# A change to a kernel

A Trainium2 kernel in raw Bass. Each change is traced through the code before it is run; then its result is given, and at the end why.

## The inputs

From the reference program:

~~~python
kernel_name = 'mk_macaron_d2_jaxref_r8_d14b69'
~~~

The reference program's inputs, by name, type and shape:

~~~text
L0_attn_x: float32 [32, 256, 128]
L0_attn_ln_g: float32 [128]
L0_attn_ln_b: float32 [128]
L0_attn_W_h: float32 [128, 512]
L0_attn_b_h: float32 [512]
L0_attn_W_qk: float32 [128, 128]
L0_attn_b_qk: float32 [128]
L0_attn_os_gamma: float32 [4, 128]
L0_attn_os_beta: float32 [4, 128]
L0_attn_rel_emb: float32 [32, 1]
L0_attn_W_out: float32 [256, 128]
L0_attn_b_out: float32 [128]
L0_ffn_w1: float32 [512, 128]
L0_ffn_b1: float32 [512]
L0_ffn_w2: float32 [128, 512]
L0_ffn_b2: float32 [128]
L1_attn_Wq: float32 [128, 1024]
L1_attn_Wk: float32 [128, 1024]
L1_attn_Wv: float32 [128, 1024]
L1_attn_Wg: float32 [128, 1024]
L1_attn_bg: float32 [1024]
L1_attn_Wo: float32 [1024, 128]
L1_ffn_router_w: float32 [128, 8]
L1_ffn_router_b: float32 [8]
L1_ffn_w_c_fc: float32 [8, 128, 512]
L1_ffn_b_c_fc: float32 [8, 1, 512]
L1_ffn_w_gate: float32 [8, 128, 512]
L1_ffn_b_gate: float32 [8, 1, 512]
L1_ffn_w_c_proj: float32 [8, 512, 128]
L1_ffn_b_c_proj: float32 [8, 1, 128]
~~~

## The kernel

This version passes the check below. Parts that the changes do not touch are left out, as marked.

~~~python
from contextlib import ExitStack
import numpy as np
import concourse.bass as bass
from concourse import mybir
F32 = mybir.dt.float32
BF16 = mybir.dt.bfloat16
U32 = mybir.dt.uint32
ALU = mybir.AluOpType
ACT = mybir.ActivationFunctionType
AX = mybir.AxisListType
P = 128
BATCHES, SEQ, DIM = 32, 256, 128
TILES = SEQ // P
SPARE = 5
X_TILES = (BATCHES + SPARE) * TILES
EPS = 1e-5
FFN_HID = 512
FC = FFN_HID // P
GROUP = 32
HID = 256
EC = HID // P
BUCKETS = 32
HEADS, DIM_HEAD = 16, 64
INNER = HEADS * DIM_HEAD
PAIRS = INNER // P
EXPERTS, TOP_K = 8, 2
CAP = int(1.2 * TOP_K * SEQ // EXPERTS)
MOE_HID = 512
MC = MOE_HID // P
QUAD = 4
SLOTS = QUAD * CAP
OFF_BLOCK = -1e30
ROOT_GUESS = 1597463007.0
NEWTON = 3
PIECES = 1 + NEWTON
AHEAD = 56
AHEAD_ATTENTION = 44
X_PART = 16
KNOWN = 2
LANDED = 4
class Signal:
    def __init__(self, core, name, per=1, credit=0):
        self.sem = core.sem(name)
        self.per, self.credit = per, credit * per
    def at(self, b, lag=0, j=None):
        j = self.per - 1 if j is None else j
        return b * self.per + (lag * self.per + j + 1 + self.credit)
class Core:
    def __init__(self, nc, ctx):
        self.nc, self.ctx, self.stage = nc, ctx, "all"
        self.whole = ctx
        self.taken, self.spent = [], []
    def sb(self, name, shape, dt=F32):
        return self.ctx.enter_context(self.nc.sbuf_tensor(f"{self.stage}_{name}", shape, dt))
    def banks(self, n=8):
        return [self.ctx.enter_context(self.nc.psum_tensor(f"{self.stage}_bank{i}", [P, 512], F32))
                for i in range(n)]
    def dma_sem(self, name):
        return self.whole.enter_context(self.nc.semaphore(f"{self.stage}_{name}"))
    def sem(self, name):
        s = self.ctx.enter_context(self.nc.semaphore(f"{self.stage}_{name}"))
        self.taken.append(s.num)
        return s
    def leave(self, outer):
        self.ctx, nums, self.taken = outer, sorted(self.taken), []
        self.spent = []
        for n in nums:
            if self.spent and self.spent[-1].stop == n:
                self.spent[-1] = range(self.spent[-1].start, n + 1)
            else:
                self.spent.append(range(n, n + 1))
# ... lines 72 to 95 left out
            def _(sp):
                sp.dma_start(k.ident[:, :], d["ident"]).then_inc(w_in, 16)
                sp.dma_start(w1[:, :, :], d["w1"].rearrange("(c p) d -> p c d", p=P)).then_inc(w_in, 16)
                sp.dma_start(w2[:, 0, :], d["w2"]).then_inc(w_in, 16)
                for i in range(KNOWN):
                    sp.dma_start(k.x[:, X_PART * i:X_PART * (i + 1), :], xv[:, X_PART * i:X_PART * (i + 1), :]).then_inc(k.x_in[i], 16)
            @block.gpsimd
            def _(pool):
                nc.gpsimd.memset(k.zeros[:, :], 0.0).then_inc(prepared, 1)
                nc.gpsimd.iota(k.slot_ids[:, :], [[1, EXPERTS * CAP]], base=1, channel_multiplier=0,
                               allow_small_or_imprecise_dtypes=True).then_inc(prepared, 1)
                nc.gpsimd.iota(k.batch_row[:, :, :].rearrange("p (b t) h -> p b (t h)", t=TILES), [[CAP, BATCHES], [0, TILES * TOP_K]], base=-1,
                               channel_multiplier=0, allow_small_or_imprecise_dtypes=True).then_inc(prepared, 1)
# ... lines 109 to 121 left out
            def _(pe):
                for i in range(2):
                    pe.wait_ge(bin_ready, i + 1)
                    for c in range(FC):
                        last = nc.tensor.transpose(bank[i][:, c * P:(c + 1) * P], bin_w[:, i, c * P:(c + 1) * P], k.ident[:, :])
                    last.then_inc(wt_ps, 1)
            @block.vector
            def _(dve):
                def link(ins):
                    chain.link(dve, ins)
# ... lines 132 to 151 left out
    def __init__(self, k, name):
        self.sem, self.n = k.sem(name), 0
    def link(self, dve, ins):
        self.n += 1
        ins.then_inc(self.sem, 1)
        dve.wait_ge(self.sem, self.n)
class Norm:
    def __init__(self, k, i):
        self.k, self.roots = k, 1
        self.mean = k.sb(f"mean{i}", [P, X_TILES])
        self.var = k.sb(f"var{i}", [P, 2, X_TILES])
        self.tmp = k.sb(f"norm_tmp{i}", [P, 2, X_TILES])
        self.r = k.sb(f"rstd{i}", [P, 2, X_TILES])
        self.rstd, self.rstd2 = self.r[:, 0, :], self.r[:, 1, :]
# ... lines 166 to 179 left out
    def newton(self, dve, chain, lo, hi):
        nc, c, n = self.k.nc, slice(lo, hi), self.roots
        tmp, v, r = self.tmp[:, 0:n, c], self.var[:, 0:n, c], self.r[:, 0:n, c]
        chain.link(dve, nc.vector.scalar_tensor_tensor(tmp, r, -0.5, r, ALU.mult, ALU.mult))
        chain.link(dve, nc.vector.tensor_tensor(tmp, tmp, v, ALU.mult))
        chain.link(dve, nc.vector.scalar_tensor_tensor(r, tmp, 1.5, r, ALU.add, ALU.mult))
    def columns(self, dve, chain, lo, hi):
        self.moments(dve, chain, lo, hi)
        for _ in range(NEWTON):
            self.newton(dve, chain, lo, hi)
    def piece(self, dve, chain, lo, hi, n):
        if n == 0:
            self.moments(dve, chain, lo, hi)
        else:
            self.newton(dve, chain, lo, hi)
    def apply(self, dst, b, lag, t, rstd=None):
        i = b * TILES + (lag * TILES + t)
        r = self.rstd if rstd is None else rstd
        nc = self.k.nc
        return nc.vector.tensor_scalar(dst, self.k.x[:, i, :], self.mean[:, i:i + 1] if isinstance(i, int) else self.mean[:, bass.ds(i, 1)],
                                       r[:, i:i + 1] if isinstance(i, int) else r[:, bass.ds(i, 1)], ALU.subtract, ALU.mult)
def x_of(k, b, lag=0, n=TILES):
    i = b * TILES + lag * TILES
    return k.x[:, i:i + n, :] if isinstance(i, int) else k.x[:, bass.ds(i, n), :]
def stats_of(k, b, t):
    return k.nc.vector.bn_stats(k.stats[:, b * TILES + t, :], k.x[:, b * TILES + t, :])
# ... lines 206 to 221 left out
def weights_less_last_row(k, pool, last_row, done):
    nc = k.nc
    pool.wait_ge(k.last_row_in, 16)
    nc.gpsimd.tensor_tensor(k.wv1[:, :, 0:DIM_HEAD], k.wv[:, :].rearrange("p (h d) -> p h d", d=DIM_HEAD),
                            last_row[:, :].rearrange("p (h d) -> p h d", d=DIM_HEAD), ALU.subtract).then_inc(done, 1)
    nc.gpsimd.tensor_copy(k.wv1[:, :, DIM_HEAD:], k.ident[:, None, P - 1:P].broadcast_to([P, HEADS, 1])).then_inc(done, 1)
    pool.wait_ge(done, 2)
class RouteAhead:
    TKE = TOP_K * EXPERTS
    def __init__(self, k, batches, norm, steps, tiles, experts, ps, rows, room=None):
        self.k, self.nc, self.batches, self.norm, self.rows = k, k.nc, batches, norm, rows
        self.first, self.every, self.lags = steps
        self.tiles, self.experts = tiles, experts
        self.xT_bank, self.logits_bank, self.counts_bank, self.sent = ps
        if room is None:
            self.xn = k.sb("route_xn", [P, TILES, DIM])[:, :, :]
            self.rest = k.sb("route_rest", [P, TILES, DIM])[:, :, :]
            self.xT = k.sb("route_xT", [P, TILES, DIM])[:, :, :]
        else:
            self.xn, self.rest, self.xT = room
        self.hots = 1 if room is not None else 2
        self.parts = k.sb("route_parts", [P, 2, 3, TILES, DIM], BF16)
        self.hot = k.sb("route_hot", [P, self.hots, TILES, EXPERTS * CAP], BF16)
        self.logits = k.sb("route_logits", [P, TILES, EXPERTS])
        self.top = k.sb("route_top", [P, TILES, 8])
        self.top_at = k.sb("route_top_at", [P, TILES, 8], U32)
        self.top_atf = k.sb("route_top_atf", [P, TILES, TOP_K])
        self.mask = k.sb("route_mask", [P, TILES, TOP_K, EXPERTS], BF16)
        self.masked = k.sb("route_masked", [P, TILES, TOP_K, EXPERTS])
        self.pos = k.sb("route_pos", [P, TILES, TOP_K])
        self.base = k.sb("route_row_base", [P, TILES, TOP_K])
        self.over = k.sb("route_over", [P, TILES, TOP_K])
        self.slot = k.sb("route_slot", [P, TILES, TOP_K])
        self.xn_ready = k.sem("route_xn_ready")
        self.step = k.sem("route_split_step")
        self.split_done = k.sem("route_parts_ready")
        self.xT_ps = k.sem("route_xT_in_psum")
        self.xT_sb = k.sem("route_xT_ready")
        self.logits_ps = k.sem("route_logits_in_psum")
        self.logits_sb = k.sem("route_logits_read")
        self.counts_sb = k.sem("route_counts_read")
        self.chain = Chain(k, "route_chain")
        self.chosen = k.sem("route_chosen")
        self.mask_sb = k.sem("route_mask_ready")
        self.count_ps = k.sem("route_count_in_psum")
        self.routed = k.sem("route_slots_ready")
        self.hot_first = k.sem("route_first_choice_hot")
        self.hot_sb = k.sem("route_hot_ready")
        self.sent_ps = k.sem("route_sent_in_psum")
        self.sent_sb = k.sem("route_rows_ready")
    def at(self, what, turn):
        n = turn - self.first - self.lags[what]
        return n // self.every if n >= 0 and n % self.every == 0 and n // self.every < self.batches else None
    def last_turn(self):
        return self.first + self.every * (self.batches - 1) + max(self.lags.values())
# ... lines 277 to 361 left out
    def banks_read(self, pe, turn):
        for what, done, per, g in [("copy0", self.xT_sb, 1, 0), ("choose", self.logits_sb, 1, 0), ("assign", self.counts_sb, 1, 0),
                                   ("land0", self.sent_sb, 2, 0), ("land1", self.sent_sb, 2, 1)]:
            n = self.at(what, turn)
            if n is not None:
                pe.wait_ge(done, per * n + g + 1)
# ... lines 368 to 381 left out
        def link(ins):
            self.chain.link(dve, ins)
# ... lines 384 to 482 left out
                def bias(b):
                    pool.wait_ge(xn_ready.sem, xn_ready.at(b))
                    nc.gpsimd.tensor_tensor(x_of(k, b), x_of(k, b), k.b2_half[:, None, :].broadcast_to([P, TILES, DIM]),
                                            ALU.add).then_inc(biased.sem, 1)
# ... lines 487 to 497 left out
                def normalise(b, lag, par):
                    dve.wait_ge(xT_ps.sem, xT_ps.at(b, lag - 2))
                    for t in range(TILES):
                        last = norm.apply(xn[:, par, t, :], b, lag, t)
                    last.then_inc(xn_ready.sem, 1)
                def split_rest(b, lag, par):
                    dve.wait_ge(high_sb.sem, high_sb.at(b, lag))
                    if route and b + lag:
                        dve.wait_ge(xT_sb.sem, xT_sb.at(b, lag - 1))
                    nc.vector.tensor_tensor(rest[:, :], bank[4][:, 0:SEQ], parts[:, par, 0, :], ALU.subtract).then_inc(rest_sb.sem, 1)
                def low_part(b, lag, par):
                    dve.wait_ge(mid_sb.sem, mid_sb.at(b, lag))
                    nc.vector.tensor_tensor(parts[:, par, 2, :], rest[:, :], parts[:, par, 1, :], ALU.subtract).then_inc(xT_sb.sem, 1)
                def add_out(b):
                    dve.wait_ge(o_ps.sem, o_ps.at(b))
                    if route:
                        dve.wait_ge(biased.sem, biased.at(b))
                    nc.vector.scalar_tensor_tensor(x_of(k, b), bank[5][:, 0:SEQ].rearrange("p (t d) -> p t d", t=TILES), 0.5,
                                                   x_of(k, b), ALU.mult, ALU.add).then_inc(summed.sem, 1)
# ... lines 517 to 587 left out
                def transpose(b, lag, par):
                    pe.wait_ge(xn_ready.sem, xn_ready.at(b, lag))
                    pe.wait_ge(rest_sb.sem, rest_sb.at(b, lag - 1))
                    for t in range(TILES):
                        last = nc.tensor.transpose(bank[4][:, t * P:(t + 1) * P], xn[:, par, t, :], k.ident[:, :])
                    last.then_inc(xT_ps.sem, 1)
# ... lines 594 to 634 left out
                def high_part(b, lag, par):
                    act.wait_ge(xT_ps.sem, xT_ps.at(b, lag))
                    if not (isinstance(b, int) and lag < 2):
                        act.wait_ge(h_ps.sem, h_ps.at(b, lag - 2))
                    nc.scalar.copy(parts[:, par, 0, :], bank[4][:, 0:SEQ]).then_inc(high_sb.sem, 1)
                def middle_part(b, lag, par):
                    act.wait_ge(rest_sb.sem, rest_sb.at(b, lag))
                    nc.scalar.copy(parts[:, par, 1, :], rest[:, :]).then_inc(mid_sb.sem, 1)
# ... lines 643 to 680 left out
def gau_stage(k, name):
    nc = k.nc
    with ExitStack() as ctx:
# ... lines 684 to 706 left out
        QK, V, GATE, KV, T, OUT, SIM, LQ = range(8)
# ... lines 708 to 737 left out
            def _(sp):
                for spent in k.spent:
                    sp.sem_clear(spent)
                flat = k.rows_out.rearrange("(p n) d -> p (n d)", p=P).rearrange("p (m w) -> p m w", w=512)
                sp.dma_start(flat, k.zeros[:, None, :].broadcast_to([P, ROWS * DIM // P // 512, 512])).then_inc(k.zeroed, 16)
# ... lines 743 to 746 left out
                def transpose_z(b, lag):
                    pe.wait_ge(z_ready.sem, z_ready.at(b, lag))
                    pe.wait_ge(nT_sb.sem, nT_sb.at(b, lag - 1))
                    pe.wait_ge(lk_sb.sem, lk_sb.at(b, lag - 1))
                    for t in range(TILES):
                        last = nc.tensor.transpose(bank[T][:, t * P:(t + 1) * P], z[:, t, :], k.ident[:, :])
                    last.then_inc(z_ps.sem, 1)
                def project_qk(b, lag):
                    pe.wait_ge(nT_sb.sem, nT_sb.at(b, lag))
                    pe.wait_ge(qk_sb.sem, qk_sb.at(b, lag - 1))
                    nc.tensor.matmul(bank[QK][:, 0:SEQ], k.w_qk[:, :], nT[:, :], start=True, stop=True).then_inc(qk_ps.sem, 1)
                def project_v(b, lag):
                    pe.wait_ge(v_biased.sem, v_biased.at(b, lag - 1))
                    for t in range(TILES):
                        last = nc.tensor.matmul(bank[V][:, t * HID:(t + 1) * HID], nT[:, t * P:(t + 1) * P],
                                                k.w_h[:, 0:HID], start=True, stop=True)
                    last.then_inc(v_ps.sem, 1)
                def project_gate(b, lag):
                    pe.wait_ge(gate_sb.sem, gate_sb.at(b, lag - 1))
                    for c in range(EC):
                        last = nc.tensor.matmul(bank[GATE][:, c * SEQ:(c + 1) * SEQ], k.w_h[:, HID + c * P:HID + (c + 1) * P],
                                                nT[:, :], start=True, stop=True)
                    last.then_inc(gate_ps.sem, 1)
                def transpose_lin_k(b, lag):
                    pe.wait_ge(lk_head.sem, lk_head.at(b, lag))
                    pe.wait_ge(lk_sb.sem, lk_sb.at(b, lag - 1))
                    pe.wait_ge(nT_sb.sem, nT_sb.at(b, lag))
                    for t in range(TILES):
                        last = nc.tensor.transpose(bank[T][:, SEQ + t * P:SEQ + (t + 1) * P], lin_kT[:, t * P:(t + 1) * P], k.ident[:, :])
                    last.then_inc(lk_ps.sem, 1)
                def similarity(b, lag):
                    pe.wait_ge(q_head.sem, q_head.at(b, lag, 0))
                    pe.wait_ge(qk_head.sem, qk_head.at(b, lag))
                    pe.wait_ge(sim_biased.sem, sim_biased.at(b, lag - 1))
                    for t in range(TILES):
                        s = slice(t * P, (t + 1) * P)
                        last = nc.tensor.matmul(bank[SIM][:, s], quad_kT[:, s], quad_qT[:, s], start=True, stop=True)
                    last.then_inc(sim_ps.sem, 1)
                def keys_values(b, par):
                    pe.wait_ge(lk_sb.sem, lk_sb.at(b))
                    pe.wait_ge(v_sb.sem, v_sb.at(b))
                    pe.wait_ge(kv_sb.sem, kv_sb.at(b, -1))
                    for t in range(TILES):
                        last = nc.tensor.matmul(bank[KV][:, 0:HID], lin_k[:, par, t, :], v[:, par, t, :], start=(t == 0), stop=(t == 1))
                    last.then_inc(kv_ps.sem, 1)
# ... lines 792 to 842 left out
                def silu_qk(b, lag):
                    act.wait_ge(qk_ps.sem, qk_ps.at(b, lag))
                    act.wait_ge(lk_head.sem, lk_head.at(b, lag - 1))
                    act.wait_ge(q_head.sem, q_head.at(b, lag - 1))
                    act.wait_ge(qk_head.sem, qk_head.at(b, lag - 1))
                    nc.scalar.activation(qkT[:, :], bank[QK][:, 0:SEQ], ACT.Silu, bias=k.b_qk[:, :]).then_inc(qk_sb.sem, 1)
                def quadratic_key(b, lag):
                    act.wait_ge(qk_sb.sem, qk_sb.at(b, lag))
                    act.wait_ge(sim_ps.sem, sim_ps.at(b, lag - 1))
                    nc.scalar.activation(quad_kT[:, :], qkT[:, :], ACT.Identity, bias=k.os_beta[:, 2:3],
                                         scale=k.os_gamma[:, 2:3]).then_inc(qk_head.sem, 1)
                def silu_v(b, lag, par):
                    act.wait_ge(v_biased.sem, v_biased.at(b, lag))
                    act.wait_ge(lq_ps.sem, lq_ps.at(b, lag - 2))
                    nc.scalar.activation(v[:, par, :, :], v_pre[:, :, :], ACT.Silu).then_inc(v_sb.sem, 1)
                def copy_kv(b):
                    act.wait_ge(kv_ps.sem, kv_ps.at(b))
                    act.wait_ge(lq_ps.sem, lq_ps.at(b, -1))
                    nc.scalar.activation(kv[:, :], bank[KV][:, 0:HID], ACT.Copy, scale=1.0 / SEQ).then_inc(kv_sb.sem, 1)
# ... lines 862 to 869 left out
                def copy_lin_k(b, lag, par, first=False):
                    act.wait_ge(lk_ps.sem, lk_ps.at(b, lag))
                    if not first:
                        act.wait_ge(kv_ps.sem, kv_ps.at(b, lag - 2))
                    nc.scalar.copy(lin_k[:, par, :, :], bank[T][:, SEQ:2 * SEQ].rearrange("p (t d) -> p t d", t=TILES)).then_inc(lk_sb.sem, 1)
                def copy_nT(b, lag, first=False):
                    act.wait_ge(z_ps.sem, z_ps.at(b, lag))
                    if not first:
                        act.wait_ge(gate_ps.sem, gate_ps.at(b, lag - 1))
                    nc.scalar.activation(nT[:, :], bank[T][:, 0:SEQ], ACT.Identity, bias=k.ln_b[:, :], scale=k.ln_g[:, :]).then_inc(nT_sb.sem, 1)
# ... lines 880 to 905 left out
                def hold_wait():
                    pool.nop(nofuse=True)
                def square(b, lag, par):
                    pool.wait_ge(sim_biased.sem, sim_biased.at(b, lag))
                    pool.wait_ge(lq_ps.sem, lq_ps.at(b, lag - 2))
                    hold_wait()
                    nc.gpsimd.tensor_scalar(relu[:, :, :], sim[:, :, :], 0.0, None, ALU.max).then_inc(relu_sb.sem, 1)
                    pool.wait_ge(relu_sb.sem, relu_sb.at(b, lag))
                    nc.gpsimd.tensor_tensor(attnT[:, par, :, :], relu[:, :, :], relu[:, :, :], ALU.mult).then_inc(attn_sb.sem, 1)
# ... lines 915 to 923 left out
                def residual_scales(lo, hi, at):
                    nc.vector.tensor_scalar(grow[:, lo:hi], norm.rstd[:, lo:hi], 1.0, None, ALU.add).then_inc(scales, 1)
                    nc.vector.scalar_tensor_tensor(shift[:, lo:hi], norm.mean[:, lo:hi], -1.0, norm.rstd[:, lo:hi], ALU.mult, ALU.mult).then_inc(scales, 1)
                    dve.wait_ge(scales, at)
                def column(v, i):
                    return v[:, i:i + 1] if isinstance(i, int) else v[:, bass.ds(i, 1)]
                def x_tile(i):
                    return k.x[:, i, :]
                def normalise(b, lag):
                    dve.wait_ge(z_ps.sem, z_ps.at(b, lag - 1))
                    for t in range(TILES):
                        last = norm.apply(z[:, t, :], b, lag, t, norm.rstd2)
                    last.then_inc(z_ready.sem, 1)
                def residual(b):
                    dve.wait_ge(z_ready.sem, z_ready.at(b))
                    for t in range(TILES):
                        i = b * TILES + t
                        nc.vector.scalar_tensor_tensor(x_tile(i), x_tile(i), column(grow, i), k.b_out[:, :],
                                                       ALU.mult, ALU.add).then_inc(spread.sem, 1)
                def split_heads(b, lag, par):
                    dve.wait_ge(qk_sb.sem, qk_sb.at(b, lag))
                    for h, dst, was_read, back, done in ((3, lin_kT[:, :], lk_ps, 1, lk_head), (0, quad_qT[:, :], sim_ps, 1, q_head),
                                                         (1, lin_qT[:, par, :], lq_ps, 2, q_head)):
                        dve.wait_ge(was_read.sem, was_read.at(b, lag - back))
                        nc.vector.tensor_scalar(dst, qkT[:, :], k.os_gamma[:, h:h + 1], k.os_beta[:, h:h + 1],
                                                ALU.mult, ALU.add).then_inc(done.sem, 1)
                def bias_v(b, lag):
                    dve.wait_ge(v_ps.sem, v_ps.at(b, lag))
                    dve.wait_ge(v_sb.sem, v_sb.at(b, lag - 1))
                    nc.vector.tensor_tensor(v_pre[:, :, :], bank[V][:, :].rearrange("p (t e) -> p t e", t=TILES),
                                            k.b_v[:, None, :].broadcast_to([P, TILES, HID]), ALU.add).then_inc(v_biased.sem, 1)
                def gate_result(b, par):
                    dve.wait_ge(lq_ps.sem, lq_ps.at(b))
                    dve.wait_ge(gate_sb.sem, gate_sb.at(b))
                    dve.wait_ge(out_ps.sem, out_ps.at(b, -1))
                    nc.vector.tensor_tensor(gatedT[:, :, :], bank[LQ][:, :].rearrange("p (c n) -> p c n", c=EC),
                                            gateT[:, par, :, :], ALU.mult).then_inc(gated.sem, 1)
                def attention(b, lag):
                    dve.wait_ge(sim_ps.sem, sim_ps.at(b, lag))
                    dve.wait_ge(attn_sb.sem, attn_sb.at(b, lag - 1))
                    nc.vector.scalar_tensor_tensor(sim[:, :, :], bank[SIM][:, 0:SEQ].rearrange("p (t n) -> p t n", t=TILES), 1.0 / GROUP,
                                                   k.pos_bias[:, None, :].broadcast_to([P, TILES, P]), ALU.mult, ALU.add).then_inc(sim_biased.sem, 1)
# ... lines 966 to 1010 left out
def lin_stage(k, name, route):
    nc = k.nc
    UNITS, HU, OUTS, HALVES = 4, 512, 2 * TILES * 2, 2
    DH1 = DIM_HEAD + 1
    SCALE = float(DIM_HEAD) ** -0.5
    with ExitStack() as ctx:
# ... lines 1017 to 1064 left out
            def _(sp):
                for spent in k.spent:
                    sp.sem_clear(spent)
# ... lines 1068 to 1071 left out
                def transpose_x(b, lag):
                    pe.wait_ge(xn_ready.sem, xn_ready.at(b, lag))
                    pe.wait_ge(oT_sb.sem, oT_sb.at(b, lag - 2, 3))
                    for t in range(TILES):
                        last = nc.tensor.transpose(bank[7][:, t * P:(t + 1) * P], xn[:, t, :], k.ident[:, :])
                    last.then_inc(xT_ps.sem, 1)
                def K(b, lag, j):
                    if j == 0:
                        pe.wait_ge(xT_sb.sem, xT_sb.at(b, lag))
                    pe.wait_ge(g_sb.sem, g_sb.at(b, lag - 1, (j + 2) % UNITS))
                    nc.tensor.matmul(bank[j][:, :], xT[:, j // 2 * P:(j // 2 + 1) * P], k.wk[:, j % 2 * HU:(j % 2 + 1) * HU],
                                     start=True, stop=True).then_inc(k_ps.sem, 1)
# ... lines 1084 to 1101 left out
                def G(b, lag, j):
                    pe.wait_ge(q_sb.sem, q_sb.at(b, lag, j))
                    for i in range(2):
                        c = 2 * j + i
                        last = nc.tensor.matmul(bank[(j + 2) % UNITS][:, i * SEQ:(i + 1) * SEQ], k.wg[:, c * P:(c + 1) * P], xT[:, :],
                                                start=True, stop=True)
                    last.then_inc(g_ps.sem, 1)
# ... lines 1109 to 1212 left out
                def copy_xT(b, lag, first=False):
                    act.wait_ge(xT_ps.sem, xT_ps.at(b, lag))
                    if not first:
                        act.wait_ge(g_ps.sem, g_ps.at(b, lag - 1))
                    nc.scalar.copy(xT[:, :], bank[7][:, 0:SEQ]).then_inc(xT_sb.sem, 1)
                def negative(b, lag, j, ps, negs, place):
                    act.wait_ge(ps.sem, ps.at(b, lag, j))
                    nc.scalar.activation(neg[:, j, :], bank[place][:, :], ACT.Relu, scale=-1.0).then_inc(negs.sem, 1)
                def exponential(b, lag, j, negs, exps):
                    act.wait_ge(negs.sem, negs.at(b, lag, j))
                    nc.scalar.activation(neg[:, j, :], neg[:, j, :], ACT.Exp, scale=-1.0).then_inc(exps.sem, 1)
                def copy_xk(b, lag, h):
                    if h == 0:
                        act.wait_ge(kv_ps.sem, kv_ps.at(b, lag - 1))
                    act.wait_ge(xk_ps.sem, xk_ps.at(b, lag, h))
                    nc.scalar.copy(xk[:, h, :], bank[h][:, :]).then_inc(xk_sb.sem, 1)
# ... lines 1229 to 1232 left out
                    for r in range(2):
                        s, e = slice(r * 64, r * 64 + 64), slice(r * DH1, (r + 1) * DH1)
                        last = nc.scalar.copy(kv[s, 4 * g:4 * g + 4, e],
                                              bank[4 + g][s, 0:4 * DH1].rearrange("p (i e) -> p i e", i=4))
                    last.then_inc(kv_sb.sem, 1)
                def gates(b, lag, j):
                    if j == 0:
                        act.wait_ge(oT_sb.sem, oT_sb.at(b, lag - 1))
                    act.wait_ge(g_ps.sem, g_ps.at(b, lag, j))
                    for i in range(2):
                        c = 2 * j + i
                        last = nc.scalar.activation(tanh[:, c, :], bank[(j + 2) % UNITS][:, i * SEQ:(i + 1) * SEQ], ACT.Tanh,
                                                    bias=k.bg_half[:, c:c + 1], scale=0.5)
                    last.then_inc(g_sb.sem, 1)
                def keys(b, lag, j):
                    negative(b, lag, j, k_ps, k_neg, j)
                def keys_exp(b, lag, j):
                    exponential(b, lag, j, k_neg, k_exp)
                def queries(b, lag):
                    for j in range(UNITS):
                        negative(b, lag, j, q_ps, q_neg, (j + 2) % UNITS)
                        if j:
                            exponential(b, lag, j - 1, q_neg, q_exp)
                    exponential(b, lag, UNITS - 1, q_neg, q_exp)
                copy_xT(0, 0, first=True)
                for j in range(UNITS):
                    keys(0, 0, j)
                    if j:
                        keys_exp(0, 0, j - 1)
                keys_exp(0, 0, UNITS - 1)
                for h in range(HALVES):
                    copy_xk(0, 0, h)
                queries(0, 0)
                act.wait_ge(ready, 2)
                for j in range(UNITS):
                    gates(0, 0, j)
                copy_kv(0, 0, 0)
                copy_kv(0, 0, 1)
                copy_xT(0, 1)
                def turn(b):
                    if isinstance(b, int):
                        routing.on_scalar(act, b)
                    keys(b, 1, 0)
                    keys_exp(b, 1, 0)
                    keys(b, 1, 1)
                    keys_exp(b, 1, 1)
                    keys(b, 1, 2)
                    keys_exp(b, 1, 2)
                    keys(b, 1, 3)
                    keys_exp(b, 1, 3)
                    negative(b, 1, 0, q_ps, q_neg, 2)
                    exponential(b, 1, 0, q_neg, q_exp)
                    copy_xk(b, 1, 0)
                    copy_xk(b, 1, 1)
                    for j in range(1, UNITS):
                        negative(b, 1, j, q_ps, q_neg, (j + 2) % UNITS)
                        exponential(b, 1, j, q_neg, q_exp)
                    gates(b, 1, 0)
                    gates(b, 1, 1)
                    copy_kv(b, 1, 0)
                    copy_kv(b, 1, 1)
                    gates(b, 1, 2)
                    gates(b, 1, 3)
                    copy_xT(b, 2)
                with act.Fori(0, LINEAR_FROM) as b:
                    turn(b)
                for b in range(LINEAR_FROM, BATCHES - 1):
                    turn(b)
                for b in range(BATCHES - 1, routing.last_turn() + 1):
                    routing.on_scalar(act, b)
            @block.gpsimd
            def _(pool):
                nc.gpsimd.memset(xn1[:, :, DIM - 1:], 1.0).then_inc(ready, 1)
                nc.gpsimd.memset(kv[:, :, :], 0.0).then_inc(ready, 1)
                pool.wait_ge(ready, 2)
                pool.sem_inc(xk_ps.sem, xk_ps.credit)
                def copy_rows(b):
                    pool.wait_ge(xn_ready.sem, xn_ready.at(b))
                    pool.nop(nofuse=True)
                    pool.wait_ge(xk_ps.sem, xk_ps.at(b, -1))
                    pool.nop(nofuse=True)
                    nc.gpsimd.tensor_copy(xn1[:, :, 0:DIM - 1], xn[:, :, 0:DIM - 1]).then_inc(xn1_ready.sem, 1)
                copy_rows(0)
                k.carried.gather(pool)
                with pool.Fori(1, LINEAR_FROM + 2) as b:
                    copy_rows(b)
                for b in range(LINEAR_FROM, BATCHES - 1):
                    if b + 2 < BATCHES:
                        copy_rows(b + 2)
                    routing.on_gpsimd(pool, b)
            @block.vector
            def _(dve):
                for s in (o_sb, oT_sb, summed):
                    dve.sem_inc(s.sem, s.credit)
                def normalise(b, lag):
                    dve.wait_ge(xT_ps.sem, xT_ps.at(b, lag - 1))
                    if not (isinstance(b, int) and b + lag == 0):
                        dve.wait_ge(xn1_ready.sem, xn1_ready.at(b, lag - 1))
                    for t in range(TILES):
                        last = norm.apply(xn[:, t, :], b, lag, t)
                    last.then_inc(xn_ready.sem, 1)
                def key_feature(b, lag, j):
                    if j == 0:
                        dve.wait_ge(xk_ps.sem, xk_ps.at(b, lag - 1))
                    dve.wait_ge(k_exp.sem, k_exp.at(b, lag, j))
                    nc.vector.scalar_tensor_tensor(k_feat[:, j // 2, j % 2 * HU:(j % 2 + 1) * HU], bank[j][:, :], 0.0, neg[:, j, :],
                                                   ALU.max, ALU.add).then_inc(k_sb.sem, 1)
                def query_feature(b, lag, j):
                    dve.wait_ge(o_ps.sem, o_ps.at(b, lag - 1, 2 * j + 1))
                    dve.wait_ge(q_exp.sem, q_exp.at(b, lag, j))
                    nc.vector.scalar_tensor_tensor(qT[:, 2 * j:2 * j + 2, :].rearrange("p c n -> p (c n)"), bank[(j + 2) % UNITS][:, :], 0.0, neg[:, j, :],
                                                   ALU.max, ALU.add).then_inc(q_sb.sem, 1)
                def divide(b, n):
                    u, t = n // 2, n % 2
                    ps = bank[4 + n % 2][:, 0:4 * DH1].rearrange("p (h e) -> p h e", e=DH1)
                    dve.wait_ge(o_ps.sem, o_ps.at(b, 0, n))
                    nc.vector.tensor_scalar(den[:, n % 2, :, None], ps[:, :, DIM_HEAD:], 1e-6, 2.0 / SCALE, ALU.max, ALU.mult).then_inc(den_done.sem, 1)
                    dve.wait_ge(den_done.sem, den_done.at(b, 0, 2 * n))
                    nc.vector.reciprocal(zinv[:, n % 2, :], den[:, n % 2, :]).then_inc(den_done.sem, 1)
                    dve.wait_ge(den_done.sem, den_done.at(b, 0, 2 * n + 1))
                    dve.wait_ge(oT_ps.sem, oT_ps.at(b, -1, u))
                    nc.vector.tensor_tensor(heads[:, t, u * 256:(u + 1) * 256].rearrange("p (h d) -> p h d", d=DIM_HEAD),
                                            ps[:, :, 0:DIM_HEAD], zinv[:, n % 2, :, None].broadcast_to([P, 4, DIM_HEAD]),
                                            ALU.mult).then_inc(o_sb.sem, 1)
                def gate(b, u):
                    dve.wait_ge(oT_ps.sem, oT_ps.at(b, 0, u))
                    dve.wait_ge(g_sb.sem, g_sb.at(b, 0, u))
                    dve.wait_ge(y_ps.sem, y_ps.at(b, -1))
                    nc.vector.scalar_tensor_tensor(gT[:, 2 * u:2 * u + 2, :], tanh[:, 2 * u:2 * u + 2, :], 1.0,
                                                   bank[6 + u % 2][:, :].rearrange("p (c n) -> p c n", c=2),
                                                   ALU.add, ALU.mult).then_inc(oT_sb.sem, 1)
                def update(b):
                    dve.wait_ge(y_ps.sem, y_ps.at(b))
                    nc.vector.tensor_tensor(x_of(k, b), bank[6][:, 0:SEQ].rearrange("p (t d) -> p t d", t=TILES), x_of(k, b),
                                            ALU.add).then_inc(summed.sem, 1)
                    dve.wait_ge(summed.sem, summed.at(b))
                    for t in range(TILES):
                        last = stats_of(k, b, t)
                    last.then_inc(stat.sem, 1)
                normalise(0, 0)
                normalise(0, 1)
                for j in range(UNITS):
                    key_feature(0, 0, j)
                for j in range(UNITS):
                    query_feature(0, 0, j)
                def turn(b):
                    routes = isinstance(b, int) and b >= LINEAR_FROM
                    normalise(b, 2)
                    divide(b, 0)
                    divide(b, 1)
                    if routes:
                        routing.read_psum(dve, b)
                    key_feature(b, 1, 0)
                    divide(b, 2)
                    key_feature(b, 1, 1)
                    divide(b, 3)
                    key_feature(b, 1, 2)
                    gate(b, 0)
                    key_feature(b, 1, 3)
                    divide(b, 4)
                    divide(b, 5)
                    if routes:
                        routing.on_vector(dve, b)
                    gate(b, 1)
                    divide(b, 6)
                    query_feature(b, 1, 0)
                    gate(b, 2)
                    divide(b, 7)
                    query_feature(b, 1, 1)
                    gate(b, 3)
                    query_feature(b, 1, 2)
                    query_feature(b, 1, 3)
                    update(b)
                for b, carried in enumerate(k.carried.batches):
                    turn(b)
                    k.carried.combine(dve, carried, late)
                norm.columns(dve, chain, AHEAD_ATTENTION, X_TILES)
                with dve.Fori(len(k.carried.batches), LINEAR_FROM) as b:
                    turn(b)
                dve.wait_ge(stat.sem, stat.at(route - 1))
                ahead.columns(dve, chain, 0, TILES * route)
                for b in range(LINEAR_FROM, BATCHES - 1):
                    if b == AHEAD // TILES:
                        dve.wait_ge(stat.sem, stat.at(AHEAD // TILES - 1))
                        ahead.columns(dve, chain, TILES * route, AHEAD)
                    turn(b)
                b = BATCHES - 1
                for n in range(OUTS):
                    divide(b, n)
                    if n >= 3 and n % 2 == 1:
                        gate(b, n // 2 - 1)
                gate(b, UNITS - 1)
                update(b)
                dve.wait_ge(stat.sem, stat.at(BATCHES - 1))
        k.norms.reverse()
        k.leave(outer)
class Plan:
    def __init__(self, chunks, route_step, combine_in):
        self.chunks, self.route_step, self.combine_in = chunks, route_step, combine_in
FIRST_PLAN = Plan((4, 5, 5, 5, 5, 5, 3), (5, 5, 5, 5, 5, 9), (None, (11, 5), (11, 5), (11, 5), (11, 5), (11, 5), (16, 5)))
LAST_PLAN = Plan((4, 5, 5, 5, 5, 5, 3), (5, 5, 5, 5, 5, 9), (None, (11, 5), (11, 5), (11, 5), (11, 5), (11, 5), (15, 4)))
TURNS_AHEAD = 7, 5, {"norm": 0, "transpose0": 1, "split": 1, "copy0": 2, "router": 2, "choose": 2, "mask": 3, "count": 4, "assign": 4,
                     "first": 5, "hot0": 6, "hot1": 7, "send0": 8, "land0": 9, "send1": 9, "land1": 10}
LINEAR_FROM = 16
LINEAR_AHEAD = LINEAR_FROM, 3, {"norm": 0, "transpose0": 0, "split": 0, "copy0": 1, "router": 1, "choose": 2, "mask": 2, "count": 2,
                                "assign": 3, "first": 3, "hot0": 4, "hot1": 4, "send0": 4, "land0": 5, "send1": 5, "land1": 6}
ROUTE_LAGS = {"norm": 0, "transpose": 1, "router": 2, "mask": 3, "count": 4, "assign": 5, "hot0": 8, "hot1": 9,
              "send0": 10, "send1": 11}
GATHER_LEAD = 5
EXPERT_ROWS = BATCHES * CAP
ROWS = EXPERTS * EXPERT_ROWS
FAR = 1048576.0
HALF = EXPERTS * CAP // 2
class Chunk:
    def __init__(self, sizes, n):
        self.n = n
        first = sum(sizes[:n])
        self.batches = list(range(first, first + sizes[n]))
        self.first, self.width = first * CAP, sizes[n] * CAP
        self.whole = self.width // P
        self.left = self.width - self.whole * P
        self.blocks = self.whole + (self.left > 0)
        self.stores = (self.whole > 0) + (self.left > 0)
class Carried:
    def __init__(self, k, batches, not_gathered, last_kept, gather_rows, add_rows):
        self.k, self.batches, self.not_gathered = k, batches, not_gathered
        self.last_kept, self.gather_rows, self.add_rows = last_kept, gather_rows, add_rows
    def gather(self, pool):
        for kept, at in self.last_kept:
            pool.wait_ge(kept, at)
        for b in self.not_gathered:
            self.gather_rows(b)
    def combine(self, dve, b, late):
        n = 3 * (b - self.batches[0])
        def link(ins):
            ins.then_inc(late, 1)
            dve.wait_ge(late, n + 1)
        self.add_rows(b, link, late)
        dve.wait_ge(late, n + 2)
        for t in range(TILES):
            last = stats_of(self.k, b, t)
        last.then_inc(late, 1)
        dve.wait_ge(late, n + 3)
def moe_stage(k, name, how, out=None):
    nc = k.nc
    sizes = how.chunks
    OWN = sizes[0]
    plan = [Chunk(sizes, n) for n in range(len(sizes))]
    UNITS = len(plan) * EXPERTS
    WIDE = max(c.width for c in plan)
    BLOCKS = max(c.blocks for c in plan)
    XN, PARTS = 3, 3
    TKE = TOP_K * EXPERTS
    FC, GATE, SENT, OUT, ROUTE = 0, 2, 4, 5, 6
    LOGITS, COUNTS = SEQ, SEQ + 64
    with ExitStack() as ctx:
        outer, k.ctx, k.stage = k.ctx, ctx, name
        norm, ahead = k.norms
        ahead.roots = 1
        norm_chain = Chain(k, "norm_chain")
        xn = k.sb("xn", [P, XN, TILES, DIM])
        parts = k.sb("parts", [P, PARTS, 3, TILES, DIM], BF16)
        rest = k.sb("rest", [P, TILES, DIM])
        hot = k.sb("hot", [P, 2, TILES, EXPERTS * CAP], BF16)
        xT = k.sb("xT", [P, 2, SEQ])
        logits = k.sb("logits", [P, 2, TILES, EXPERTS])
        top = k.sb("top", [P, 2, TILES, 8])
        top_at = k.sb("top_at", [P, 2, TILES, 8], U32)
        top_atf = k.sb("top_atf", [P, 2, TILES, TOP_K])
        mask = k.sb("mask", [P, 2, TILES, TOP_K, EXPERTS], BF16)
        masked = k.sb("masked", [P, 2, TILES, TOP_K, EXPERTS])
        gap = k.sb("gap", [P, 2, TILES, 1])
        th = k.sb("tanh_gap", [P, 2, TILES, 1])
        pos = k.sb("pos", [P, 2, TILES, TOP_K])
        base = k.sb("row_base", [P, 2, TILES, TOP_K])
        over = k.sb("over", [P, 2, TILES, TOP_K])
        slot = k.sb("slot", [P, 2, TILES, TOP_K])
        prob, take_at, landed = k.prob, k.take_at, k.landed
        rowsT = k.rowsT if out is None else k.sb("rowsT", [P, 2, EXPERTS, WIDE])
        rows = [(rowsT[:, 0, :, :] if out is None else k.rows_ahead) if c.n == 0 else rowsT[:, c.n % 2, :, :] for c in plan]
        th_ahead = k.sb("tanh_gap_ahead", [P, OWN * TILES])
        tanh_ahead = k.sem("tanh_of_ahead_ready")
        fc = k.sb("fc", [P, MC, WIDE])
        act_in = k.sb("act", [P, 2, MC, BLOCKS * P])
        expert_out = k.sb("expert_out", [P, 2, BLOCKS, DIM])
        bank = k.banks()
        xn_ready = k.sem("xn_ready")
        step = k.sem("split_step")
        split_done = k.sem("parts_ready")
        xT_ps = k.sem("xT_in_psum")
        xT_sb = k.sem("xT_ready")
        logits_ps = k.sem("logits_in_psum")
        chain = k.sem("route_chain")
        chosen = k.sem("chosen")
        tanh_done = k.sem("tanh_ready")
        mask_sb = k.sem("gap_and_mask_ready")
        count_ps = k.sem("count_in_psum")
        routed = k.sem("routed")
        hot_first = k.sem("first_choice_hot")
        hot_sb = k.sem("hot_ready")
        sent_ps = k.sem("sent_in_psum")
        sent_sb = k.sem("sent_ready")
        cleared = k.sem("act_cleared")
        fc_ps = k.sem("fc_in_psum")
        gate_ps = k.sem("gate_in_psum")
        fc_sb = k.sem("fc_ready")
        prod_sb = k.sem("product_ready")
        act_sb = k.sem("silu_ready")
        down_ps = k.sem("expert_out_in_psum")
        down_sb = k.sem("expert_out_ready")
        kept = [k.dma_sem(f"expert_out_stored{i}") for i in range(2)]
        gathered = [k.dma_sem(f"gathered{i}") for i in range(LANDED)]
        combined = k.sem("combined")
        stored = k.dma_sem("stored") if out is not None else None
        def unit(i):
            return plan[i // EXPERTS], i % EXPERTS
        def chunk_of(b):
            return next(c for c in plan if b in c.batches)
        def kept_at(i):
            return 16 * sum(unit(m)[0].stores for m in range(i % 2, i + 1, 2))
        def slots_of(c):
            work = [{} for _ in range(MC * EXPERTS)]
            if c.n + 1 < len(plan):
                for i, b in enumerate(plan[c.n + 1].batches):
                    for what, lag in ROUTE_LAGS.items():
                        work[i * how.route_step[c.n] + lag][what] = b
            if c.n:
                first, gap_of = how.combine_in[c.n]
                for i, b in enumerate(plan[c.n - 1].batches):
                    if first + i * gap_of < len(work):
                        work[first + i * gap_of]["combine"] = b
                        work[first + i * gap_of - GATHER_LEAD]["gather"] = b
            return list(enumerate(work))
        def last_units(c):
            return c.n * EXPERTS + EXPERTS - 2, c.n * EXPERTS + EXPERTS - 1
        def gather_rows(b):
            for t in range(TILES):
                for h in range(TOP_K):
                    i = b * TILES + t
                    nc.gpsimd.indirect_dma_start(landed[:, b % LANDED, t, h, :], None, k.rows_out,
                                                 bass.IndirectOffsetOnAxis(take_at[:, i, h:h + 1], 0),
                                                 bounds_check=ROWS - 1, oob_is_err=False).then_inc(gathered[b % LANDED], 16)
        def add_rows(b, link, done):
            k.nc.vector.wait_ge(gathered[b % LANDED], 16 * TILES * TOP_K * (b // LANDED + 1))
            for h in range(TOP_K):
                for t in range(TILES):
                    i = b * TILES + t
                    last = nc.vector.scalar_tensor_tensor(k.x[:, i, :], landed[:, b % LANDED, t, h, :], prob[:, i, h:h + 1],
                                                          k.x[:, i, :], ALU.mult, ALU.add)
                if h == 0:
                    link(last)
            last.then_inc(done, 1)
        order = [(c, slots_of(c)) for c in plan]
        last_kept = [(kept[i % 2], kept_at(i)) for i in last_units(plan[-1])]
        mixed = {work["combine"] for c, slots in order for s, work in slots if "combine" in work}
        with nc.Block() as block:
            @block.sync
            def _(sp):
                for spent in k.spent:
                    sp.sem_clear(spent)
                dst = k.rows_out.rearrange("(e s) d -> e s d", e=EXPERTS)
                final = out.rearrange("b (t p) d -> p (b t) d", p=P) if out is not None else None
                def keep(i):
                    c, e = unit(i)
                    sp.wait_ge(down_sb, i + 1)
                    if c.whole:
                        sp.dma_start(dst[e, c.first:c.first + c.whole * P, :].rearrange("(j p) d -> p j d", p=P),
                                     expert_out[:, i % 2, 0:c.whole, :]).then_inc(kept[i % 2], 16)
                    if c.left:
                        sp.dma_start(dst[e, c.first + c.whole * P:c.first + c.width, :],
                                     expert_out[0:c.left, i % 2, c.whole, :]).then_inc(kept[i % 2], 16)
                def store(c):
                    lo, hi = c.batches[0], c.batches[-1] + 1
                    sp.wait_ge(combined, hi)
                    sp.dma_start(final[:, lo * TILES:hi * TILES, :], k.x[:, lo * TILES:hi * TILES, :]).then_inc(stored, 16)
                sp.wait_ge(k.zeroed, 16)
                for i in range(UNITS):
                    keep(i)
                    if out is not None and i % EXPERTS == EXPERTS - 1 and 2 * EXPERTS - 1 <= i < UNITS - 1:
                        store(plan[i // EXPERTS - 1])
                if out is not None:
                    store(plan[-2])
                    store(plan[-1])
                    sp.wait_ge(stored, 16 * len(plan))
            @block.gpsimd
            def _(pool):
                steps = [0]
                def link(ins):
                    steps[0] += 1
                    ins.then_inc(step, 1)
                    pool.wait_ge(step, steps[0])
                def split(b):
                    pool.wait_ge(xn_ready, b + 1)
                    if b >= PARTS:
                        pool.wait_ge(sent_ps, 2 * (b - PARTS) + 2)
                    part = [parts[:, b % PARTS, q, :, :] for q in range(3)]
                    x = xn[:, b % XN, :, :]
                    link(nc.gpsimd.tensor_copy(part[0], x))
                    link(nc.gpsimd.tensor_tensor(rest[:, :, :], x, part[0], ALU.subtract))
                    link(nc.gpsimd.tensor_copy(part[1], rest[:, :, :]))
                    nc.gpsimd.tensor_tensor(part[2], rest[:, :, :], part[1], ALU.subtract).then_inc(split_done, 1)
                    pool.wait_ge(split_done, b + 1)
                def first_choice(b):
                    pool.wait_ge(routed, b + 1)
                    pool.wait_ge(sent_ps, 2 * (b - 2) + 2)
                    for t in range(TILES):
                        nc.gpsimd.tensor_scalar(hot[:, b % 2, t, :], k.slot_ids[:, :], slot[:, b % 2, t, 0:1], None,
                                                ALU.is_equal).then_inc(hot_first, 1)
                def gather(b):
                    if b >= LANDED:
                        pool.wait_ge(combined, b - LANDED + 1)
                    gather_rows(b)
                def rows_kept(c):
                    for i in last_units(c):
                        pool.wait_ge(kept[i % 2], kept_at(i))
# ... lines 1648 to 1669 left out
                def transpose_x(b):
                    pe.wait_ge(xn_ready, b + 1)
                    if b >= 2:
                        pe.wait_ge(routed, b - 1)
                    for t in range(TILES):
                        last = nc.tensor.transpose(bank[ROUTE + b % 2][:, t * P:(t + 1) * P], xn[:, b % XN, t, :], k.ident[:, :])
                    last.then_inc(xT_ps, 1)
                def router(b):
                    pe.wait_ge(xT_sb, b + 1)
                    for t in range(TILES):
                        at = LOGITS + t * EXPERTS
                        last = nc.tensor.matmul(bank[ROUTE + b % 2][:, at:at + EXPERTS], xT[:, b % 2, t * P:(t + 1) * P],
                                                k.w_router[:, :], start=True, stop=True)
                    last.then_inc(logits_ps, 1)
# ... lines 1684 to 1751 left out
                def copy_xT(b):
                    act.wait_ge(xT_ps, b + 1)
                    if b >= 2:
                        act.wait_ge(logits_ps, b - 1)
                    nc.scalar.copy(xT[:, b % 2, :], bank[ROUTE + b % 2][:, 0:SEQ]).then_inc(xT_sb, 1)
                def tanh(b):
                    act.wait_ge(mask_sb, b + 1)
                    if b >= 2:
                        act.wait_ge(routed, b - 1)
                    nc.scalar.activation(th[:, b % 2, :, :], gap[:, b % 2, :, :], ACT.Tanh, scale=0.5).then_inc(tanh_done, 1)
# ... lines 1762 to 1777 left out
                def silu(i, h):
                    c, e = unit(i)
                    act.wait_ge(prod_sb, i * MC + 2 * h + 2)
                    a = act_in[:, i % 2, 2 * h:2 * h + 2, 0:c.width]
                    nc.scalar.activation(a, a, ACT.Silu).then_inc(act_sb, 1)
# ... lines 1783 to 1802 left out
                def link(ins):
                    links[0] += 1
                    ins.then_inc(chain, 1)
                    dve.wait_ge(chain, links[0])
                def normalise(b):
                    if b >= XN:
                        dve.wait_ge(split_done, b - XN + 1)
                        dve.wait_ge(xT_ps, b - XN + 1)
                    for t in range(TILES):
                        last = norm.apply(xn[:, b % XN, t, :], b, 0, t)
                    last.then_inc(xn_ready, 1)
# ... lines 1814 to 1855 left out
                def prob_ahead():
                    dve.wait_ge(tanh_ahead, 1)
                    nc.vector.tensor_scalar(prob[:, 0:OWN * TILES, 0], th_ahead[:, :], 0.25, 0.25, ALU.mult, ALU.add)
                    link(nc.vector.tensor_scalar(prob[:, 0:OWN * TILES, 1], th_ahead[:, :], -0.25, 0.25, ALU.mult, ALU.add))
                def second_choice(b, t):
                    dve.wait_ge(hot_first, TILES * (b - OWN) + t + 1)
                    dve.wait_ge(routed, b + 1)
                    nc.vector.scalar_tensor_tensor(hot[:, b % 2, t, :], k.slot_ids[:, :], slot[:, b % 2, t, 1:2], hot[:, b % 2, t, :],
                                                   ALU.is_equal, ALU.add).then_inc(hot_sb, 1)
# ... lines 1865 to 1882 left out
                def combine(b):
                    add_rows(b, link, combined)
                    dve.wait_ge(combined, b + 1)
                    for t in range(TILES):
                        stats_of(k, b, t)
# ... lines 1888 to 1925 left out
def bucket_onehot():
    n = np.arange(GROUP)[:, None] - np.arange(GROUP)[None, :]
    half, exact = BUCKETS // 2, BUCKETS // 4
    small = np.abs(n) < exact
    far = np.log(np.maximum(np.abs(n), 1).astype(np.float32) / np.float32(exact)) / np.float32(np.log(128 / exact))
    large = np.minimum(exact + (far * np.float32(half - exact)).astype(np.int32), half - 1)
    bucket = (n < 0) * half + np.where(small, np.abs(n), large)
    return np.ascontiguousarray(np.tile(bucket.T, (P // GROUP, 1)).astype(np.float32))
def program(nc, d):
    with ExitStack() as ctx:
# ... lines 1936 to 1942 left out
        def load(name, shape, dt=F32):
            t = k.sb(name, shape, dt)
            at = (slice(None),) * len(shape)
            k.resident.append((t[at], d[name]))
            return t
# ... lines 1948 to 1966 left out
        k.rows_out = nc.dram_tensor("rows_out", (ROWS, DIM), F32, kind="Internal").ap()
# ... lines 1968 to 2015 left out
        with ExitStack() as pair:
            k.ctx = pair
            k.rows_ahead = k.sb("rows_ahead", [P, EXPERTS, LAST_PLAN.chunks[0] * CAP])
            lin_stage(k, "lin4", LAST_PLAN.chunks[0])
            moe_stage(k, "moe5", LAST_PLAN, d["out"])
def device_inputs(v):
    def rows(a):
        return np.ascontiguousarray(np.broadcast_to(a[None, :], (P, a.shape[0])))
    def columns(a):
        return np.ascontiguousarray(a.reshape(-1, P).T)
    def chunks(a):
        return np.ascontiguousarray(a.reshape(-1, P, a.shape[-1]).transpose(1, 0, 2))
# ... lines 2028 to 2050 left out
def kernel(**inputs):
# ... lines 2052 to 2055 left out
    for name, a in device_inputs(inputs).items():
        arrays[f"in_{name}"] = a
        d[name] = nc.dram_tensor(f"in_{name}", a.shape, mybir.dt.from_np(a.dtype), kind="ExternalInput").ap()
    d["out"] = nc.dram_tensor("out", (BATCHES, SEQ, DIM), F32, kind="ExternalOutput").ap()
# ... lines 2060 to 2063 left out
~~~

## The check

Each version is built for the chip and then run in the instruction-level simulator with its race detector on. The run must end, and the outputs must be finite and agree with the reference within bounds. A version can fail by a data race, a semaphore race, a deadlock, NaN or inf, wrong values, a read of memory that it has not written, or a refusal by the build. The simulator fills memory that was never written with NaN and refuses most reads of bytes that still belong to an earlier tile. The race detector takes semaphore waits and drains, with what follows from them, as order. Queue order serves between TensorE's matmuls and transposes, except in the row-tile case below; on another engine it does not order a compute instruction's write after an earlier compute instruction's read, whatever the distance. It also counts as data races, when nothing orders them, two engines on one PSUM bank and 32-partition quadrant, reads included; two matmuls from different row tiles of one tiling mode into one bank and quadrant; and two Pool instructions in which different Q7 cores both read or both write the same 16 partitions, the cores being counted from each operand's start partition. A wait on an engine's compute instruction covers its earlier compute instructions. Most reads of SBUF or PSUM bytes last written under another tensor's name are refused, padding included.

## Change 1, to the kernel above

~~~diff
--- before.py
+++ after.py
@@ -1430,7 +1430,8 @@
     def __init__(self, chunks, route_step, combine_in):
         self.chunks, self.route_step, self.combine_in = chunks, route_step, combine_in
 FIRST_PLAN = Plan((4, 5, 5, 5, 5, 5, 3), (5, 5, 5, 5, 5, 9), (None, (11, 5), (11, 5), (11, 5), (11, 5), (11, 5), (16, 5)))
-LAST_PLAN = Plan((4, 5, 5, 5, 5, 5, 3), (5, 5, 5, 5, 5, 9), (None, (11, 5), (11, 5), (11, 5), (11, 5), (11, 5), (15, 4)))
+LAST_PLAN = Plan((4, 5, 5, 5, 5, 5, 2, 1), (5, 5, 5, 5, 5, 9, 9),
+                 (None, (11, 5), (11, 5), (11, 5), (11, 5), (11, 5), (18, 5), (22, 6)))
 TURNS_AHEAD = 7, 5, {"norm": 0, "transpose0": 1, "split": 1, "copy0": 2, "router": 2, "choose": 2, "mask": 3, "count": 4, "assign": 4,
                      "first": 5, "hot0": 6, "hot1": 7, "send0": 8, "land0": 9, "send1": 9, "land1": 10}
 LINEAR_FROM = 16
~~~

### Trace

1. The diff has one hunk, and it replaces `LAST_PLAN`. The chunks go from (4,5,5,5,5,5,3) to (4,5,5,5,5,5,2,1). `route_step` gains a seventh entry, 9. `combine_in[6]` goes from (15,4) to (18,5), and `combine_in[7]` = (22,6) is new. This touches only `moe5`: `plan`, `UNITS`, `slots_of`, `mixed`, `kept_at`, the `rows` slots, and the semaphores `combined`, `gathered`, `kept` and `stored`.

2. Sizes. `CAP` = 76. The chunks sum to 32 batches: 0-3, 4-8, 9-13, 14-18, 19-23, 24-28, 29-30, 31. `UNITS` goes from 56 to 64. `WIDE` stays 380 and `BLOCKS` stays 3, so the printed SBUF shapes do not grow. `LAST_PLAN.chunks[0]` stays 4, so `lin4` and `rows_ahead` are unchanged.

3. Are the small chunks legal in `keep`? Chunk 6 has width 152, whole 1, left 24 and stores 2. Chunk 7 has width 76, whole 0, left 76, blocks 1 and stores 1. `if c.whole:` skips the empty DMA for chunk 7, and `kept_at` sums `stores` unit by unit, so for i = 62 and i = 63 it counts one store for each chunk 7 unit. These counts agree. The bodies of `down` and `multiply` are left out.

4. Does routing fit into the slots? Each chunk has `MC * EXPERTS` = 32 slots. From chunk 4, the last batch lands at 4*5+11 = 31. From chunk 5, two batches reach 9+11 = 20. From chunk 6, one batch reaches 11. No index leaves `work`, and `route_step[6]` exists. The rows slot `c.n % 2` alternates 0 then 1 for chunks 6 and 7. Nothing fails there.

5. Where do the combines fall? `slots_of` enters a combine only `if first + i * gap_of < len(work)`.
 - Chunk 5, (11,5): batches 19-23 at 11, 16, 21, 26 and 31. All are placed.
 - Chunk 6, (18,5): batches 24-28 would be at 18, 23, 28, 33 and 38. Only 24, 25 and 26 are placed; 27 and 28 are dropped.
 - Chunk 7, (22,6): batches 29 and 30 at 22 and 28. Both are placed.
 The old (15,4) gave 15, 19, 23, 27 and 31, so all five were placed and only the last chunk was left over.

6. Does skipping 27 and 28 matter? `mixed` lacks 27, 28 and 31, and a tail may combine what is missing. The order in the slots is now ..., 26, 29, 30, with 27 and 28 in no slot. `combine(b)` runs `add_rows(b, link, combined)`, which increments `combined` once, and then `dve.wait_ge(combined, b + 1)`. After batch 26, `combined` is 27. `combine(29)` in slot 22 of chunk 7 raises it to 28 and then waits for 30. Only VectorE's `combine` increments this semaphore in the printed code, and the waiting engine is VectorE itself. A tail holding 27 and 28 would come after the slots on that queue. The wait cannot be met.

7. Is that point reached, or does something stop sooner? On the sync queue, `store(plan[i // EXPERTS - 1])` runs when i % 8 == 7 and 15 <= i < 63. With 64 units, i = 55 now qualifies (before, it equalled `UNITS - 1` and was excluded). It calls `store(plan[5])`, whose `hi` = 29, so SP waits at `sp.wait_ge(combined, hi)` for 29. At most 27 combines come from the slots up to the end of chunk 6, and chunk 7's batch 29 adds only one, giving 28. SP stays parked, `keep(56)` is never issued, and the final stores into `out` never go out.

8. What of the gathers? In chunk 7, `gather(29)` at slot 17 waits for `combined` >= 26, and `gather(30)` at 23 waits for 27. Both are met. `gathered[1]` for batch 29 needs 64*8 = 512, and batches 1, 5, ..., 29 supply it. Thus gathers do not rescue or pre-empt the stall. `landed` slots 1 and 2 were read by the combines of 25 and 26, so no overwrite is seen there.

9. Could the left-out slot loop on VectorE combine 27 and 28 before 29? It is not printed. The printed dictionary gives it no such entry, and `mixed` is the record used for leftovers, which points to a tail. For SP to pass, both would have to be combined without chunk 7's later units being kept. Nothing printed does that.

10. Weighing: shapes, routing and store counts close. Two independent waits on `combined` cannot be met: SP wanting 29 after unit 55, and VectorE wanting 30 after having made 28. Both hold on every schedule and no earlier race shows, so the forecast is a deadlock in `moe5`, first met at `store(plan[5])`.

Verdict before the run: it deadlocks (chance of passing: 3 in 100).

### Result

The version deadlocked.

~~~text
DeadlockException: Deadlock detected!
simulate(): machine quiescent with 19 timeline(s) still parked — deadlock:
  Core 0: DVE waits for SP, SP waits for DVE.
  The program has branches, so an instruction said to be still to come may never run.
  Core 0: DVE is stuck at I-25686 (TensorTensor, kernel.py:1881): moe5_expert_out_stored0 (Sem142) is 896 and must be >= 912. SP I-18420 (DMACopy, kernel.py:1603) would add 16, but comes 1 instruction after I-18418, where SP is stuck; 3 more instructions would add to it.
  Core 0: SP is stuck at I-18418 (DMACopy, kernel.py:1608): moe5_combined (Sem136) is 27 and must be >= 29. DVE I-25718 (TensorScalarPtr, kernel.py:1581) would add 1, but comes 20 instructions after I-25686, where DVE is stuck; 4 more instructions would add to it.
  Core 0: PL is stuck at I-19226 (EventSemaphore, just before kernel.py:1573): moe5_expert_out_stored0 (Sem142) is 896 and must be >= 960. SP I-18420 (DMACopy, kernel.py:1603) would add 16, but com
~~~

## Trying a fix

Step 7 found the fault: SP's `moe5_combined` is 27, needing 29. DVE's wait for 912 on `moe5_expert_out_stored0`, at 896, needs `keep(56)` behind it. Step 5 names the line: `(18,5)`. Batches 27 and 28 need chunk 6 slots; the former pair `(15, 4)` supplies them.

~~~diff
--- before.py
+++ after.py
@@ -1432,5 +1432,5 @@
 FIRST_PLAN = Plan((4, 5, 5, 5, 5, 5, 3), (5, 5, 5, 5, 5, 9), (None, (11, 5), (11, 5), (11, 5), (11, 5), (11, 5), (16, 5)))
 LAST_PLAN = Plan((4, 5, 5, 5, 5, 5, 2, 1), (5, 5, 5, 5, 5, 9, 9),
-                 (None, (11, 5), (11, 5), (11, 5), (11, 5), (11, 5), (18, 5), (22, 6)))
+                 (None, (11, 5), (11, 5), (11, 5), (11, 5), (11, 5), (15, 4), (22, 6)))
 TURNS_AHEAD = 7, 5, {"norm": 0, "transpose0": 1, "split": 1, "copy0": 2, "router": 2, "choose": 2, "mask": 3, "count": 4, "assign": 4,
                      "first": 5, "hot0": 6, "hot1": 7, "send0": 8, "land0": 9, "send1": 9, "land1": 10}
~~~

Batches 24 to 28 fall in slots 15, 19, 23, 27 and 31, so `combined` can reach 29 before chunk 7. Batches 29 and 30 follow in order, leaving 31 for the likely tail. The eight stores match `16 * len(plan)`. The split into chunks of 2 and 1 stays. The remaining risk is a race or ordering fault in left-out code for the narrow last chunk, which the deadlock could have hidden; the printed counts close, so a pass is expected. Chance of passing: 88 in 100.

The patched version passed the check.

The pass confirms that restoring `(15, 4)` frees both engines, and that chunks of 2 and 1 run with correct values in the simulator; the patched version was not run on a chip. It cures the fault and adds no wait. It gives up only the later combine slots of chunk 6. The forecast's tail for batch 31 and its worry about left-out code were marked as guesses. No other printed plan needs mending.

## Why change 1 failed

The deciding rule: a combine that an in-loop `store` counts must have a slot before VectorE's first wait for a `keep` behind that store, since the store stands on SP's queue ahead of the next `keep`. `slots_of` keeps only slots below `len(work)`, and it places a chunk's batches in the next chunk alone.

VectorE likely waits at unit 58 to reuse an `expert_out` half, which closes the cycle. Pool's missing count is that of the last even unit, so its wait only follows.

Before the change, all five combines were placed and unit 55, being `UNITS - 1`, was excluded from the loop. The rule comes from the code, and the message confirms it. A chip would hang too, since the semaphore waits themselves form the cycle.

The trace in hindsight. The forecast was right. Steps 5 and 7 decided it. Step 7 is false in "chunk 7's batch 29 adds only one, giving 28": VectorE parks before that combine, so `combined` stays 27. Step 10's "after having made 28" fails for the same reason. The order fault of step 6 (29 before 27 and 28) is real in the code but lies behind the first stall and was not run. The patched version lacks it, because batch 31 is the only one without a slot and comes last. Step 6 guessed at a tail and step 9 rested on a left-out loop; the message settles that 27 and 28 are not combined before the stall. The trace missed VectorE's wait on `kept`, which closes the cycle.

To carry over. When a chunk plan is resplit, compute every combine slot against the 32-slot limit and compare the combines placed by then with the `hi` each in-loop `store` waits for, including the store that a larger `UNITS` newly admits ahead of later `keep` calls.
